# A change to a kernel

A Trainium2 kernel in raw Bass. Each change is traced through the code before it is run; then its result is given, and at the end why.

## The inputs

From the reference program:

~~~python
kernel_name = 'mk_xattn_ffn_d2_seqx_r8_a6c5c4'
~~~

The reference program's inputs, by name, type and shape:

~~~text
x: float32 [4, 256, 256]
ctx_2048: float32 [4, 256, 256]
itok_BxS_0_1023: int32 [4, 256]
mask_BxSxS2_ff0: float32 [4, 256, 256]
L0_xattn_wq: float32 [256, 256]
L0_xattn_bq: float32 [256]
L0_xattn_wk: float32 [256, 256]
L0_xattn_bk: float32 [256]
L0_xattn_wv: float32 [256, 256]
L0_xattn_bv: float32 [256]
L0_xattn_wo: float32 [256, 256]
L0_xattn_bo: float32 [256]
L0_ffn_Wg: float32 [8, 256, 256]
L0_ffn_Wu: float32 [8, 256, 256]
L0_ffn_Wd: float32 [8, 256, 256]
L0_ffn_Wr: float32 [256, 8]
L0_ffn_temperature: float32 [1]
L1_xattn_W_kvc: float32 [256, 64]
L1_xattn_W_dq: float32 [256, 96]
L1_xattn_W_uq: float32 [96, 2048]
L1_xattn_W_qr: float32 [96, 1024]
L1_xattn_W_uk: float32 [64, 2048]
L1_xattn_W_kr: float32 [64, 64]
L1_xattn_W_uv: float32 [64, 2048]
L1_xattn_W_o: float32 [2048, 256]
L1_ffn_ln1_w: float32 [256]
L1_ffn_ln2_w: float32 [256]
L1_ffn_Wq: float32 [256, 4096]
L1_ffn_Wk: float32 [256, 512]
L1_ffn_Wv: float32 [256, 512]
L1_ffn_Wo: float32 [4096, 256]
L1_ffn_Wr: float32 [256, 32]
L1_ffn_expert_bias: float32 [32]
L1_ffn_Wg: float32 [32, 256, 128]
L1_ffn_Wu: float32 [32, 256, 128]
L1_ffn_Wd: float32 [32, 128, 256]
L1_ffn_Wsg: float32 [256, 128]
L1_ffn_Wsu: float32 [256, 128]
L1_ffn_Wsd: float32 [128, 256]
~~~

## The kernel

This version passes the check below. Parts that the changes do not touch are left out, as marked.

~~~python
import math
from contextlib import ExitStack
import concourse.bass as bass
from concourse import mybir
F32 = mybir.dt.float32
F32R = mybir.dt.float32r
BF16 = mybir.dt.bfloat16
I32 = mybir.dt.int32
ALU = mybir.AluOpType
ACT = mybir.ActivationFunctionType
AX_X = mybir.AxisListType.X
P = 128
B, S, D = 4, 256, 256
TOK = B * S
NT = TOK // P
KD = D // P
# ... lines 17 to 19 left out
class Env:
# ... lines 21 to 23 left out
    def sb(self, name, shape, dt=F32, ctx=None):
        return (ctx or self.ctx).enter_context(self.nc.sbuf_tensor(name, shape, dt))
# ... lines 26 to 29 left out
    def stage(self, build, reuse=False):
# ... lines 31 to 34 left out
        with ExitStack() as self.stage_ctx:
# ... lines 36 to 38 left out
            runs, first = [], numbers[0]
            for a, b in zip(numbers, numbers[1:] + [None]):
                if b != a + 1:
                    runs.append(range(first, a + 1))
                    first = b
# ... lines 44 to 48 left out
def tokens(t):
    return slice(t * P, (t + 1) * P)
def wait_from_one(eng, sem, value):
    if value > 0:
        eng.wait_ge(sem, value)
def split3(pe, out, a, b, start, stop):
    (ah, al), (bh, bl) = a, b
    pe.matmul(out, ah, bh, start=start, stop=False, skip_group_check=True)
    pe.matmul(out, ah, bl, start=False, stop=False, skip_group_check=True)
    return pe.matmul(out, al, bh, start=False, stop=stop, skip_group_check=True)
def masked_negmax(dve, out, scores, mask, nmax):
    return dve.tensor_tensor_reduce(out, scores, mask, -1.0, LARGE, ALU.add, ALU.min, nmax)
class Group:
    def __init__(self, n, outer, inner):
        self.n, self.outer, self.inner = n, outer, inner
def pipelined(eng, outer, inner, begin, step, finish):
    begin(Group(0, 0, 0))
    for n in range(outer * inner - 1):
        cur, nxt = Group(n, n // inner, n % inner), Group(n + 1, (n + 1) // inner, (n + 1) % inner)
        step(cur, nxt, edge=nxt.inner == 0, renew=cur.inner == inner - 2 and cur.outer < outer - 1)
# ... lines 69 to 72 left out
        sb = lambda n, s, d=F32: env.sb(f"{tag}_{n}", s, d, mem)
# ... lines 74 to 151 left out
        for part in range(self.parts):
# ... lines 153 to 169 left out
def quantised_attention(env, latent):
    nc, dram, x = env.nc, env.dram, env.x
    bank = env.bank
    with ExitStack() as mem:
        sb = lambda n, s, d=F32: env.sb(f"qa_{n}", s, d, mem)
# ... lines 175 to 192 left out
        with ExitStack() as prep:
# ... lines 194 to 197 left out
            c_hi, c_lo = sp_("c_hi", [P, KD, TOK], F32R), sp_("c_lo", [P, KD, TOK], F32R)
# ... lines 199 to 325 left out
        with ExitStack() as loop:
# ... lines 327 to 332 left out
            nmax, rsum, rinv = sl("nmax", [P, 4, 2]), sl("rsum", [P, 4, 2]), sl("rinv", [P, 4, 2])
# ... lines 334 to 338 left out
            s_s, s_max, s_exp, s_inv = (sem(n) for n in ("scores_in_psum", "max_ready", "exp_ready", "row_inverse_ready"))
            s_pT, s_pTa, s_pTv = sem("pT_in_psum"), sem("pT_copied_by_scalar"), sem("pT_copied_by_vector")
            s_o, s_oc, s_oT, s_done = sem("oT_in_psum"), sem("oT_copied"), sem("o_in_psum"), sem("o_ready")
# ... lines 342 to 373 left out
            def _(act):
# ... lines 375 to 381 left out
                def exps(n):
                    for u in range(4):
                        for j in range(2):
                            act.wait_ge(s_max, 8 * n + 2 * u + j + 1)
                            act.activation(prob[:, u, j, :], prob[:, u, j, :], ACT.Exp, scale=-1.0,
                                           bias=nmax[:, u, j:j + 1], accum_out=rsum[:, u, j:j + 1]).then_inc(s_exp, 1)
# ... lines 388 to 401 left out
            def _(dve):
# ... lines 403 to 412 left out
                def maxima(n, b):
                    for u in range(4):
                        dve.wait_ge(s_s, 4 * n + u + 1)
                        for j in range(2):
                            masked_negmax(dve, prob[:, u, j, :], bank[4 + u][:, j * S:(j + 1) * S], mask[:, 2 * b + u % 2, :],
                                          nmax[:, u, j:j + 1]).then_inc(s_max, 1)
                def outputs(n):
                    for h in range(HG0):
                        if h % 2 == 0:
                            dve.wait_ge(s_o, 2 * n + h // 2 + 1)
# ... lines 423 to 428 left out
                def inverse(n):
                    dve.wait_ge(s_exp, 8 * n + 8)
                    dve.wait_ge(s_done, 2 * n + 1)
                    dve.reciprocal(rinv[:], rsum[:]).then_inc(s_inv, 1)
                def store(g):
                    dve.wait_ge(s_oT, g.n + 1)
                    dve.wait_ge(s_inv, g.n + 1)
# ... lines 436 to 464 left out
                dve.wait_ge(s_done, 2 * B * NG0 + 1)
            @block.tensor
            def _(pe):
# ... lines 468 to 476 left out
                def scores(g):
                    pe.wait_ge(s_Ta, 2 * g.n + 2)
                    pe.wait_ge(s_Tv, g.n + 1)
                    for u in range(4):
                        p, t = u // 2, u % 2
                        wait_from_one(pe, s_pTa if u % 2 == 0 else s_pTv,
                                      max(2 * g.n + u // 2 - 1, 0))
                        pe.matmul(bank[4 + u][:], qT[:, p, tokens(t)], kT[:, p].rearrange("p j n -> p (j n)"),
                                  start=True, stop=True).then_inc(s_s, 1)
                def turn_probs(n):
                    for u in range(4):
                        pe.wait_ge(s_exp, 8 * n + 2 * u + 2)
                        for k in range(2):
                            for j in range(2):
                                last = pe.transpose(pT_bank(u)[:, k, j, :], prob[:, u, j, k * P:(k + 1) * P], env.ident[:])
                        last.then_inc(s_pT, 1)
                def attend(n):
                    pe.wait_ge(s_v, 2 * n + 2)
                    pe.wait_ge(s_done, 2 * n + 1)
                    for p in range(2):
# ... lines 497 to 502 left out
                        last.then_inc(s_o, 1)
# ... lines 504 to 523 left out
        with ExitStack() as fin:
# ... lines 525 to 532 left out
            def _(act):
                for n in range(2):
                    act.wait_ge(s_oTp, n + 1)
                    act.activation(oqT[:, :, n * 512:(n + 1) * 512],
                                   bank[n][:].bitcast(BF16).rearrange("p (k q) -> p k q", k=KD), ACT.Copy).then_inc(s_oT2, 1)
# ... lines 538 to 565 left out
H1, HD1, RD = 16, 128, 64
QC, KVC = 96, 64
# ... lines 568 to 570 left out
class LatentSetup:
    def __init__(self, env, mem):
        self.e = env
        sb = lambda n, s, d=F32: env.sb(f"la_{n}", s, d, mem)
# ... lines 575 to 578 left out
        self.uvT2, self.wo = sb("uvT2", [P, H1, 2 * KVC]), sb("wo", [P, H1, D])
        self.qr = sb("qr", [QC, H1, RD])
        self.key_w = sb("key_w", [KVC, FW])
# ... lines 582 to 585 left out
        self.loads = [(self.w_kvc, "w_kvc"), (self.key_w, "key_w"), (self.key_cos, "la_cos"), (self.key_sin, "la_sin"),
                      (self.qr, "qr"), (self.w_dq, "w_dq"), (self.uqT, "uqT"), (self.ukT, "ukT"), (self.uvT2, "uvT2"),
                      (self.wo, "la_wo")]
# ... lines 589 to 592 left out
        for dst, name in self.loads:
            sp.dma_start(dst[:], self.e.dram[name]).then_inc(self.s_in, 16)
    def keep(self, mem):
        env = self.e
# ... lines 597 to 605 stand in the diff
        sem = lambda n: env.sem(f"la_{n}")
        self.kvcT = sb("kvcT", [KVC, TOK])
        self.turn_a, self.turn_b = sb("turn_a", [P, NT, RD]), sb("turn_b", [P, NT, RD])
        self.seg, self.seg_low = sb("seg", [P, NT]), sb("seg_low", [P, NT])
        self.s_bias = sem("bias_step")
        self.exact = [sb(f"exact{i}", [P, 512]) for i in range(2)]
        self.s_kvT, self.s_kvTc, self.s_key, self.s_keyc = (sem(n) for n in (
            "kv_cT_in_psum", "kv_cT_copied", "keys_in_psum", "keys_copied"))
        self.s_turn, self.s_vhi, self.s_vlo = sem("keys_turned"), sem("vals_hi_ready"), sem("vals_lo_ready")
# ... lines 615 to 621 stand in the diff
        if n < 4:
            heads = slice(4 * n, 4 * n + 4)
# ... lines 624 to 632 stand in the diff
            for k in range(KD):
                last = pe.matmul(self.bank(c)[0:KVC, :], self.w_kvc[:, k, :], self.ctxT[:, k, c * 512:(c + 1) * 512],
                                 start=k == 0, stop=k == KD - 1)
            last.then_inc(self.s_kvT, 1)
    def tensor_keys(self, pe):
        pe.wait_ge(self.s_kvTc, 2)
        for t in range(NT):
            last = pe.matmul(self.bank(2 + t // 4)[:, (t % 4) * FW:(t % 4 + 1) * FW], self.kvcT[:, tokens(t)], self.key_w[:],
# ... lines 641 to 643 left out
    def tensor_products(self, pe):
        for n in range(self.PRODUCTS):
# ... lines 646 to 649 left out
            if n < 4:
                for j in range(4):
                    h = 4 * n + j
                    last = pe.matmul(self.bank(n)[0:QC, j * KVC:(j + 1) * KVC], self.uqT[:, h, :], self.ukT[:, h, :],
# ... lines 654 to 662 stand in the diff
        act.wait_ge(self.s_in, self.n_in)
        act.activation(self.qr[:], self.qr[:], ACT.Copy, scale=LA_SCALE).then_inc(self.s_qrs, 1)
        act.wait_ge(self.s_qrs, 1)
        act.activation(self.wa_hi[:, :, KVC:], self.qr[:], ACT.Copy).then_inc(self.s_qrh, 1)
    def scalar_latent(self, act):
        for c in range(2):
            act.wait_ge(self.s_kvT, c + 1)
            act.activation(self.kvcT[:, c * 512:(c + 1) * 512], self.bank(c)[0:KVC, :], ACT.Copy).then_inc(self.s_kvTc, 1)
    def scalar_keys(self, act):
        for n in range(2):
            act.wait_ge(self.s_key, n + 1)
# ... lines 674 to 680 stand in the diff
            act.wait_ge(self.s_p, n + 1)
            if n >= 2:
                act.wait_ge(self.s_pl, n - 1)
            act.activation(exact, src, ACT.Copy, scale=scale).then_inc(self.s_pe, 1)
            act.activation(hi, src, ACT.Copy, scale=scale).then_inc(self.s_ph, 1)
# ... lines 686 to 700 left out
    def gpsimd_keys(self, pool):
        half = RD // 2
        pool.wait_ge(self.s_qrh, 1)
        pool.tensor_tensor(self.wa_lo[:, :, KVC:], self.qr[:], self.wa_hi[:, :, KVC:].bitcast(F32),
                           ALU.subtract).then_inc(self.s_qrl, 1)
        pool.wait_ge(self.s_keyc, 2)
        by_batch = lambda v: v[:].rearrange("p (b t) f -> p b t f", t=2)
        k4, a4, b4 = by_batch(self.keys), by_batch(self.turn_a), by_batch(self.turn_b)
        for t in range(2):
            cs = lambda v, lo, n: v[:, t, lo:lo + n].unsqueeze(1).broadcast_to([P, B, n])
            pool.tensor_tensor(a4[:, :, t, :], k4[:, :, t, KVC:], cs(self.key_cos, 0, RD), ALU.mult).then_inc(self.s_turn, 1)
            pool.tensor_tensor(b4[:, :, t, 0:half], k4[:, :, t, KVC + half:], cs(self.key_sin, 0, half),
# ... lines 713 to 725 stand in the diff
            pool.wait_ge(self.s_pe, n + 1)
            pool.wait_ge(self.s_ph, n + 1)
            pool.tensor_tensor(lo, exact, hi.bitcast(F32), ALU.subtract).then_inc(self.s_pl, 1)
        pool.wait_ge(self.s_pl, self.PRODUCTS)
# ... lines 730 to 733 left out
I = 128
CH = 512
NC = TOK // CH
def experts(env, tag, layer, latent=None, out=None):
    nc, dram, x = env.nc, env.dram, env.x
    E = 8 if layer == 0 else 32
# ... lines 740 to 745 left out
    with ExitStack() as mem:
        sb = lambda n, s, d=F32: env.sb(f"{tag}_{n}", s, d, mem)
# ... lines 748 to 769 left out
        if layer == 0:
            dist, zone, rank = (sb(n, [P, NT, E]) for n in ("dist", "zone", "rank"))
            in_zone_w, fallback = sb("in_zone_w", [P, NT, E]), sb("fallback", [P, NT, E])
            pairs, before = sb("pairs", [P, NT, E, E]), sb("before", [P, E, E])
# ... lines 774 to 788 left out
        Y = env.bank[0:4]
# ... lines 790 to 836 left out
        def _(pool):
# ... lines 838 to 841 left out
            pool.tensor_tensor(wr_lo[:], wr[:], wr_hi[:].bitcast(F32), ALU.subtract).then_inc(s_wr, 1)
            def lo_half(u, j, it):
# ... lines 844 to 846 left out
                pool.tensor_tensor(w_lo[j][:], stage[j][:], w_hi[j][:].bitcast(F32),
                                   ALU.subtract).then_inc(s_lo, 1)
# ... lines 849 to 859 left out
        def _(act):
# ... lines 861 to 863 left out
            act.activation(wr_hi[:], wr[:], ACT.Copy).then_inc(s_wr, 1)
            def hi_half(u, j, it, n):
# ... lines 866 to 868 left out
                act.activation(w_hi[j][:], stage[j][:], ACT.Copy).then_inc(s_hi, 1)
# ... lines 870 to 877 left out
            for c in range(NC):
                act.wait_ge(s_lg, c + 1)
                act.activation(logitT[0:32, c * CH:(c + 1) * CH], FREE[c][0:32, :], ACT.Copy).then_inc(s_lgc, 1)
# ... lines 881 to 909 left out
        def _(dve):
# ... lines 911 to 982 left out
            def unit(n):
# ... lines 984 to 994 left out
                dve.tensor_tensor(act_lo[c][:], UP[c][:], act_hi[c][:].bitcast(F32),
                                  ALU.subtract).then_inc(s_alo, 1)
# ... lines 997 to 1005 left out
        def _(pe):
# ... lines 1007 to 1044 left out
            pe.wait_ge(norm.s_lo, B)
# ... lines 1046 to 1085 left out
HG = 4
NG = H1 // HG
def latent_attention(env, setup):
    nc, x = env.nc, env.x
    keys, vals, bias, key_cos, key_sin = setup.keys, setup.vals, setup.bias, setup.key_cos, setup.key_sin
    wa_hi, wa_lo, c_hi, c_lo, w_dq = setup.wa_hi, setup.wa_lo, setup.c_hi, setup.c_lo, setup.w_dq
    with ExitStack() as mem:
        sb = lambda n, s, d=F32: env.sb(f"la_{n}", s, d, mem)
        sem = lambda n: env.sem(f"la_{n}")
        bank = env.bank
# ... lines 1096 to 1102 left out
        s_s, s_max, s_exp, s_inv, s_prob = (sem(n) for n in (
            "scores_in_psum", "max_ready", "exp_ready", "row_inverse_ready", "prob_ready"))
        s_pT, s_pTh, s_pTl = sem("pT_in_psum"), sem("pT_hi_ready"), sem("pT_lo_ready")
        s_o, s_oh, s_ol = sem("oT_in_psum"), sem("oT_hi_ready"), sem("oT_lo_ready")
        s_y, s_add = sem("y_in_psum"), sem("residual_added")
        half = RD // 2
        with ExitStack() as prep:
# ... lines 1110 to 1116 left out
            def _(pool):
                pool.wait_ge(s_wdq, 1)
                pool.tensor_tensor(w_dq_lo[:], w_dq[:], w_dq_hi[:].bitcast(F32), ALU.subtract).then_inc(s_wdq, 1)
                norm.gpsimd_rstd(pool)
            @block.scalar
            def _(act):
                act.activation(w_dq_hi[:], w_dq[:], ACT.Copy).then_inc(s_wdq, 1)
                for n in range(2):
                    act.wait_ge(s_kTp, n + 1)
                    act.activation(kT_hi[:, n * 512:(n + 1) * 512], bank[4 + n][:], ACT.Copy).then_inc(s_kTh, 1)
                norm.scalar_hi(act, bank[0:2], h_hi)
                for c in range(2):
                    act.wait_ge(s_qcp, c + 1)
                    act.activation(qcT_hi[:, c * 512:(c + 1) * 512], bank[2 + c][0:QC, :], ACT.Copy).then_inc(s_qch, 1)
            @block.vector
            def _(dve):
                norm.vector_normalise(dve)
                norm.vector_lo(dve, bank[0:2], h_hi, h_lo)
                for n in range(2):
                    dve.wait_ge(s_kTh, n + 1)
                    cols = slice(n * 512, (n + 1) * 512)
                    dve.tensor_tensor(kT_lo[:, cols], bank[4 + n][:], kT_hi[:, cols].bitcast(F32),
                                      ALU.subtract).then_inc(s_kTl, 1)
                for c in range(2):
                    dve.wait_ge(s_qch, c + 1)
                    cols = slice(c * 512, (c + 1) * 512)
                    dve.tensor_tensor(qcT_lo[:, cols], bank[2 + c][0:QC, :], qcT_hi[:, cols].bitcast(F32),
                                      ALU.subtract).then_inc(s_qcl, 1)
                dve.memset(credit[:], 0.0).then_inc(s_add, 1)
            @block.tensor
            def _(pe):
# ... lines 1148 to 1153 left out
                for c in range(2):
                    pe.wait_ge(norm.s_lo, 2 * c + 2)
                    cols = slice(c * 512, (c + 1) * 512)
                    for k in range(KD):
                        last = split3(pe, bank[2 + c][:], (w_dq_hi[:, k, :], w_dq_lo[:, k, :]),
# ... lines 1159 to 1162 left out
        sb = lambda n, s, d=F32: env.sb(f"la_{n}", s, d, mem)
        q = sb("q", [P, 2, HG, FW])
        rot_a, rot_b = sb("rot_a", [P, 2, HG, RD]), sb("rot_b", [P, 2, HG, RD])
        qT_hi, qT_lo = sb("qT_hi", [P, 2, HG, P], F32R), sb("qT_lo", [P, 2, HG, P], F32R)
# ... lines 1167 to 1179 stand in the diff
        @block.gpsimd
        def _(pool):
            def rope_sum(n, t):
                if n < B * NG:
                    pool.wait_ge(s_rot, 6 * n + 3 * t + 3)
                    pool.tensor_tensor(q[:, t, :, KVC:], rot_a[:, t], rot_b[:, t], ALU.add).then_inc(s_roped, 1)
            def normalise(n, u):
                pool.wait_ge(s_inv, 4 * n + u + 1)
                pool.tensor_tensor(prob[:, u], prob[:, u], rinv[:, u, :].unsqueeze(2).broadcast_to([P, 2, S]),
                                   ALU.mult).then_inc(s_prob, 1)
# ... lines 1190 to 1200 stand in the diff
                if n < B * NG:
                    act.wait_ge(s_q, 2 * n + t + 1)
                    act.activation(q[:, t], bank[t][:].rearrange("p (h f) -> p h f", h=HG), ACT.Copy).then_inc(s_qc, 1)
            def q_high(n):
                for t in range(2):
                    act.wait_ge(s_qT, 2 * n + t + 1)
                    act.activation(qT_hi[:, t], heads(bank[t]), ACT.Copy).then_inc(s_qTh, 1)
            def exps(n, units):
                for u in units:
                    for j in range(2):
# ... lines 1211 to 1241 stand in the diff
        def _(dve):
            def rotate(n, tiles=(0, 1)):
                for t in tiles if n < B * NG else ():
                    dve.wait_ge(s_qc, 2 * n + t + 1)
                    cs = lambda v, lo, w: v[:, t, lo:lo + w].unsqueeze(1).broadcast_to([P, HG, w])
                    q_bank = bank[t][:].rearrange("p (h f) -> p h f", h=HG)
                    dve.tensor_tensor(rot_a[:, t], q_bank[:, :, KVC:], cs(key_cos, 0, RD), ALU.mult).then_inc(s_rot, 1)
                    dve.tensor_tensor(rot_b[:, t, :, 0:half], q_bank[:, :, KVC + half:], cs(key_sin, 0, half),
                                      ALU.mult).then_inc(s_rot, 1)
                    dve.tensor_tensor(rot_b[:, t, :, half:], q_bank[:, :, KVC:KVC + half], cs(key_sin, half, half),
                                      ALU.mult).then_inc(s_rot, 1)
            def q_low(n):
                for t in range(2):
# ... lines 1255 to 1310 stand in the diff
                                   wa_lo[:].rearrange("p h f -> p (h f)")[:, bass.ts(g.inner, 512)]), True, True)
                    last.then_inc(s_q, 1)
            def turn_q(n):
                for t in range(2):
                    pe.wait_ge(s_roped, 2 * n + t + 1)
                    for h in range(HG):
                        last = pe.transpose(bank[t][:, h * P:(h + 1) * P], q[:, t, h, :], env.ident[:])
                    last.then_inc(s_qT, 1)
            def scores(g):
# ... lines 1320 to 1327 stand in the diff
                        out = bank[4 + u][:, j * S:(j + 1) * S]
# ... lines 1329 to 1337 stand in the diff
                        for j in range(2):
                            last = pe.transpose(pT_bank(u)[:, k, j, :], prob[:, u, j, k * P:(k + 1) * P], env.ident[:])
                    last.then_inc(s_pT, 1)
            def attend(g):
# ... lines 1342 to 1379 stand in the diff
NKV, REP, HD = 4, 8, 128
QKV = (REP + 2) * HD
NR = REP + 1
TURNS = [(), (0, 1), (2, 3), (4, 5), (6,), (7,)]
def grouped_attention(env):
# ... lines 1385 to 1387 left out
    bank = env.bank
    with ExitStack() as mem:
        sb = lambda n, s, d=F32: env.sb(f"ga_{n}", s, d, mem)
# ... lines 1391 to 1401 left out
        def w_high(act, g):
            act.wait_ge(s_stage, 16 * g + 16)
            for lo, w in CHUNKS:
                act.activation(w_hi[:, :, lo:lo + w], stage_w[:, :, lo:lo + w], ACT.Copy).then_inc(s_whi, 1)
        def w_low(pool, g):
            for n, (lo, w) in enumerate(CHUNKS):
                pool.wait_ge(s_whi, NCH * g + n + 1)
                pool.tensor_tensor(w_lo[:, :, lo:lo + w], stage_w[:, :, lo:lo + w], w_hi[:, :, lo:lo + w].bitcast(F32),
                                   ALU.subtract).then_inc(s_wlo, 1)
        with ExitStack() as prep:
# ... lines 1412 to 1429 left out
            def _(act):
                act.activation(env.x_in[:], x[:], ACT.Copy).then_inc(s_keep, 1)
# ... lines 1432 to 1436 left out
            def _(dve):
# ... lines 1438 to 1441 left out
                dve.wait_ge(norm.s_lo, B)
# ... lines 1443 to 1451 left out
        nmax, rsum, rinv = sb("nmax", [P, REP, 2]), sb("rsum", [P, REP, 2]), sb("rinv", [P, REP, 2])
        pT_hi, pT_lo = sb("pT_hi", [P, REP, S + P], F32R), sb("pT_lo", [P, REP, S + P], F32R)
        oT_hi, oT_lo = sb("oT_hi", [P, REP, S], F32R), sb("oT_lo", [P, REP, S], F32R)
# ... lines 1455 to 1458 left out
        s_s, s_max, s_exp, s_inv, s_prob = (sem(n) for n in (
            "scores_in_psum", "max_ready", "exp_ready", "row_inverse_ready", "prob_ready"))
        s_pT, s_pTh, s_pTl = sem("pT_in_psum"), sem("pT_hi_ready"), sem("pT_lo_ready")
        s_o, s_oh, s_ol = sem("oT_in_psum"), sem("oT_hi_ready"), sem("oT_lo_ready")
        s_y, s_add = sem("y_in_psum"), sem("residual_added")
        TILE_COLS = ((0, slice(0, P)), (1, slice(P, P + S)))
        Y = bank[7]
        TURNED = [bank[4 + h % 4] for h in range(REP)]
# ... lines 1467 to 1477 left out
        def _(pool):
            def wo_low(g):
                pool.wait_ge(s_wohi, g + 1)
                pool.tensor_tensor(wo_lo[:], stage_wo[:], wo_hi[:].bitcast(F32), ALU.subtract).then_inc(s_wolo, 1)
            def normalise(n):
                for h in range(REP):
                    pool.wait_ge(s_inv, REP * n + h + 1)
                    for t, cols in TILE_COLS:
                        pool.tensor_tensor(prob[:, h, cols], prob[:, h, cols],
                                           rinv[:, h, t:t + 1].broadcast_to([P, cols.stop - cols.start]),
                                           ALU.mult).then_inc(s_prob, 1)
            def rotate(n):
                for t in range(2):
                    pool.wait_ge(s_qc, 2 * NCH * n + NCH * t + NCH)
                    if t or n:
                        pool.wait_ge(s_rope, 2 * n + t)
                    pool.tensor_tensor(rot[:, :, half:], qkv[:, t, 0:NR * HD].rearrange("p (h f) -> p h f", h=NR)[:, :, 0:half],
                                       sin[:, t, half:].unsqueeze(1).broadcast_to([P, NR, half]),
                                       ALU.mult).then_inc(s_prot, 1)
# ... lines 1497 to 1509 left out
        def _(act):
            def wo_high(g):
                act.wait_ge(s_stwo, 16 * g + 16)
                wait_from_one(act, s_y, B * g)
                act.activation(wo_hi[:], stage_wo[:], ACT.Copy).then_inc(s_wohi, 1)
            def project(n, m):
                t, (lo, w) = m // NCH, CHUNKS[m % NCH]
                act.wait_ge(s_q, 2 * NCH * n + m + 1)
                if m == 0:
                    wait_from_one(act, s_val, 2 * n)
                act.activation(qkv[:, t, lo:lo + w], bank[m % 4][:, 0:w], ACT.Copy).then_inc(s_qc, 1)
            def pT_copy(n, h):
                act.wait_ge(s_pT, REP * n + h + 1)
                act.activation(pT_hi[:, h, :], TURNED[h][:, 0:S + P], ACT.Copy).then_inc(s_pTh, 1)
            def outputs(n):
                for p in range(4):
                    act.wait_ge(s_o, 4 * n + p + 1)
                    act.activation(oT_hi[:, 2 * p:2 * p + 2, :], bank[p][:].rearrange("p (h n) -> p h n", h=2),
                                   ACT.Copy).then_inc(s_oh, 1)
            def key_high(n):
                act.wait_ge(s_T, 5 * n + 1)
                act.activation(T_hi[:, REP, :], bank[0][:, 0:S], ACT.Copy).then_inc(s_Th, 1)
            def heads_high(n, i):
                act.wait_ge(s_T, 5 * n + i + 2)
                act.activation(T_hi[:, 2 * i:2 * i + 2, :], bank[1 - i % 2][:].rearrange("p (h n) -> p h n", h=2),
                               ACT.Copy, scale=SCALE).then_inc(s_Th, 1)
            def exps(n, heads):
                for h in heads:
                    for t, cols in TILE_COLS:
                        act.wait_ge(s_max, 2 * (REP * n + h) + t + 1)
                        act.activation(prob[:, h, cols], prob[:, h, cols], ACT.Exp, scale=-1.0,
                                       bias=nmax[:, h, t:t + 1], accum_out=rsum[:, h, t:t + 1]).then_inc(s_exp, 1)
# ... lines 1542 to 1572 left out
        def _(dve):
            def pT_low(n, heads):
                for h in heads:
                    dve.wait_ge(s_pTh, REP * n + h + 1)
                    dve.tensor_tensor(pT_lo[:, h, :], TURNED[h][:, 0:S + P], pT_hi[:, h, :].bitcast(F32),
                                      ALU.subtract).then_inc(s_pTl, 1)
# ... lines 1579 to 1589 left out
            def outputs_low(n, pairs):
                for p in pairs:
                    dve.wait_ge(s_oh, 4 * n + p + 1)
                    dve.tensor_tensor(oT_lo[:, 2 * p:2 * p + 2, :], bank[p][:].rearrange("p (h n) -> p h n", h=2),
                                      oT_hi[:, 2 * p:2 * p + 2, :].bitcast(F32), ALU.subtract).then_inc(s_ol, 1)
# ... lines 1595 to 1604 left out
            def inverse(n, h):
                dve.wait_ge(s_exp, 2 * (REP * n + h) + 2)
                dve.reciprocal(rinv[:, h, :], rsum[:, h, :]).then_inc(s_inv, 1)
            def maxima(n, heads):
                for h in heads:
                    dve.wait_ge(s_s, REP * n + h + 1)
                    for t, cols in TILE_COLS:
                        masked_negmax(dve, prob[:, h, cols], bank[4 + h % 4][:, t * S:t * S + (t + 1) * P], causal[:, (1 - t) * P:],
                                      nmax[:, h, t:t + 1]).then_inc(s_max, 1)
                    if h >= 2:
                        inverse(n, h - 2)
# ... lines 1616 to 1632 left out
            def residual(n, b):
                dve.wait_ge(s_y, n + 1)
                rows2 = x[:, bass.ds(2 * b, 2), :]
                dve.tensor_tensor(rows2, Y[:].rearrange("p (t d) -> p t d", t=2), rows2, ALU.add).then_inc(s_add, 1)
# ... lines 1637 to 1656 left out
            dve.wait_ge(s_add, B * NKV)
        @block.tensor
        def _(pe):
            def project(nxt, m):
                n = nxt.n
                t, (lo, w) = m // NCH, CHUNKS[m % NCH]
                if m < NCH:
                    pe.wait_ge(s_wlo, NCH * nxt.outer + m + 1)
                if m >= 4:
                    pe.wait_ge(s_qc, 2 * NCH * n + m - 3)
                rows = tokens(2 * nxt.inner + t)
                for k in range(KD):
                    last = split3(pe, bank[m % 4][:, 0:w], (h_hi[:, k, rows], h_lo[:, k, rows]),
                                  (w_hi[:, k, lo:lo + w], w_lo[:, k, lo:lo + w]), k == 0, k == KD - 1)
                last.then_inc(s_q, 1)
            def turn_probs(n, h):
                pe.wait_ge(s_prob, 2 * (REP * n + h) + 2)
                if h < 4:
                    pe.wait_ge(s_max, 2 * (REP * n + h + 4) + 2)
                else:
                    pe.wait_ge(s_pTl, REP * n + h - 3)
                for to, src in ((0, 0), (P, P), (S, S)):
                    last = pe.transpose(TURNED[h][:, to:to + P], prob[:, h, src:src + P], env.ident[:])
                last.then_inc(s_pT, 1)
            def attend(n, bank_free):
                pe.wait_ge(s_val, 2 * n + 2)
                for p in range(4):
                    bank_free(p)
                    pe.wait_ge(s_pTl, REP * n + (2, 4, 7, 8)[p])
                    o3 = bank[p][:].rearrange("p (h n) -> p h n", h=2)
                    heads = slice(2 * p, 2 * p + 2)
                    split3(pe, bank[p][:], (val_hi[:, 0, :], val_lo[:, 0, :]),
                           (pT_hi[:, heads, 0:S], pT_lo[:, heads, 0:S]), True, False)
                    split3(pe, o3[:, :, P:], (val_hi[:, 1, :], val_lo[:, 1, :]),
                           (pT_hi[:, heads, S:], pT_lo[:, heads, S:]), False, True).then_inc(s_o, 1)
# ... lines 1692 to 1704 left out
            def output(n, i):
                pe.wait_ge(s_ol, 4 * n + i + 1)
# ... lines 1707 to 1712 left out
            def scores(n, heads):
                for h in heads:
                    if h == 3:
                        wait_from_one(pe, s_add, n)
                    if h >= 4:
                        pe.wait_ge(s_max, 2 * (REP * n + h - 4) + 2)
                    pe.wait_ge(s_Tl, 5 * n + 2 + h // 2)
                    for t in range(2):
                        out = bank[4 + h % 4][:, t * S:(t + 1) * S]
                        last = split3(pe, out, (T_hi[:, h, tokens(t)], T_lo[:, h, tokens(t)]),
                                      (T_hi[:, REP, :], T_lo[:, REP, :]), True, True)
                    last.then_inc(s_s, 1)
# ... lines 1725 to 1741 left out
            def step(cur, nxt, edge, renew):
# ... lines 1743 to 1746 left out
                attend(cur.n, lambda p: p < 2 and pe.wait_ge(s_qc, 2 * NCH * nxt.n + 2 * NCH - 1 + p))
                pe.wait_ge(s_wolo, cur.outer + 1)
# ... lines 1749 to 1765 left out
        env.bank = [ctx.enter_context(nc.psum_tensor(f"bank{i}", [P, 512], F32)) for i in range(8)]
# ... lines 1767 to 1790 left out
def layout(i):
# ... lines 1792 to 1808 left out
    for tag, r in (("f0", i["L0_ffn_Wr"]), ("f1", i["L1_ffn_Wr"])):
        pad = np.zeros((P, KD, P), np.float32)
        pad[:, :, :r.shape[1]] = kmaj(r)
        d[f"{tag}_wr"] = pad
    d["f0_route"] = c(np.broadcast_to(i["L0_ffn_temperature"], (P, 32)))
    d["f1_route"] = c(rows(i["L1_ffn_expert_bias"]))
    d["ln2_rows"] = c(rows(i["L1_ffn_ln2_w"]))
    d["before"] = c(rows(np.tril(np.ones((8, 8), np.float32), -1)))
    d["wq_wo"] = c(np.concatenate([i[f"L0_xattn_w{n}"].reshape(2, P, D) for n in "qo"]).transpose(1, 0, 2))
    d["wkvT"] = c(np.concatenate([kmaj(i[f"L0_xattn_w{n}"].T) for n in "kv"], axis=2))
    d["l0_bias"] = c(rows(np.stack([i[f"L0_xattn_b{n}"] for n in "qkvo"])))
    d["mask"] = tok(i["mask_BxSxS2_ff0"])
    d["ctxT"] = c(i["ctx_2048"].reshape(TOK, KD, P).transpose(2, 1, 0))
    d["w_kvc"] = c(kmaj(i["L1_xattn_W_kvc"]))
    d["w_dq"] = np.zeros((P, KD, P), np.float32)
    d["w_dq"][:, :, :QC] = kmaj(i["L1_xattn_W_dq"])
# ... lines 1825 to 1831 stand in the diff
    d["la_cos"], d["la_sin"] = rotary(RD)
    d["seg"] = c(i["itok_BxS_0_1023"].reshape(NT, P).T)
    d["key_id"] = c(rows(np.arange(S, dtype=np.float32)))
    wq = kmaj(i["L1_ffn_Wq"]).reshape(P, KD, NKV, REP * HD)
    wk, wv = (kmaj(i[f"L1_ffn_W{n}"]).reshape(P, KD, NKV, HD) for n in "kv")
    d["ga_w"] = c(np.concatenate([wq, wk, wv], axis=3).transpose(2, 0, 1, 3))
    d["ga_wo"] = c(i["L1_ffn_Wo"].reshape(NKV, REP, HD, D).transpose(0, 2, 1, 3))
    d["ln1_rows"] = c(rows(i["L1_ffn_ln1_w"]))
    d["ga_cos"], d["ga_sin"] = rotary(HD)
    tri = np.where(np.tril(np.ones((P, P), bool)), 0.0, NEG)
    d["causal"] = np.concatenate([np.zeros((P, P)), tri], axis=1).astype(bf)
    return d
def rotary(width):
    import numpy as np
# ... lines 1846 to 1849 left out
        np.concatenate([a, b], axis=1).astype(np.float32).reshape(S // P, P, width).transpose(1, 0, 2))
# ... lines 1851 to 1865 left out
~~~

## The check

Each version is built for the chip and then run in the instruction-level simulator with its race detector on. The run must end, and the outputs must be finite and agree with the reference within bounds. A version can fail by a data race, a semaphore race, a deadlock, NaN or inf, wrong values, a read of memory that it has not written, or a refusal by the build. The simulator fills memory that was never written with NaN and refuses most reads of bytes that still belong to an earlier tile.

## Change 1, to the kernel above

~~~diff
--- before.py
+++ after.py
@@ -597,9 +597,9 @@
         sb = lambda n, s, d=F32: env.sb(f"la_{n}", s, d, mem)
         self.keys = sb("keys", [P, NT, FW])
         self.bias = sb("bias", [P, NT, S], BF16)
-        self.vals = sb("vals", [P, NT, 2, KVC], F32R)
+        self.vals = sb("vals", [P, NT, 2, 3 * KVC], F32R)
         self.wa_hi, self.wa_lo = sb("wa_hi", [QC, H1, FW], F32R), sb("wa_lo", [QC, H1, FW], F32R)
-        self.c_hi, self.c_lo = sb("c_hi", [P, H1, D], F32R), sb("c_lo", [P, H1, D], F32R)
+        self.c_hi, self.c_lo = sb("c_hi", [P, H1 // 2, D], F32R), sb("c_lo", [P, H1 // 2, D], F32R)
     def begin(self, mem):
         env = self.e
         sb = lambda n, s, d=F32: env.sb(f"la_{n}", s, d, mem)
@@ -615,7 +615,7 @@
         self.s_qrs, self.s_qrh, self.s_qrl = sem("qr_scaled"), sem("qr_hi_ready"), sem("qr_lo_ready")
         self.s_p, self.s_pe, self.s_ph, self.s_pl = (sem(n) for n in (
             "product_in_psum", "product_copied", "product_hi_ready", "product_lo_ready"))
-    PRODUCTS = 12
+    PRODUCTS = 8
     def bank(self, n):
         return self.e.bank[n % 4]
     def product(self, n):
@@ -624,9 +624,9 @@
             view = lambda v: v[0:QC, 0:4 * KVC].rearrange("p (h c) -> p h c", h=4)
             return view(self.bank(n)[:]), view(self.exact[n % 2][:]), self.wa_hi[:, heads, 0:KVC], \
                 self.wa_lo[:, heads, 0:KVC], LA_SCALE
-        heads = slice(2 * n - 8, 2 * n - 6)
+        pairs = slice(2 * n - 8, 2 * n - 6)
         view = lambda v: v.rearrange("p (h d) -> p h d", h=2)
-        return view(self.bank(n)[:]), view(self.exact[n % 2][:]), self.c_hi[:, heads, :], self.c_lo[:, heads, :], 1.0
+        return view(self.bank(n)[:]), view(self.exact[n % 2][:]), self.c_hi[:, pairs, :], self.c_lo[:, pairs, :], 1.0
     def tensor_latent(self, pe):
         pe.wait_ge(self.s_in, self.n_in)
         for c in range(2):
@@ -654,9 +654,10 @@
                                      start=True, stop=True)
             else:
                 for j in range(2):
-                    h = 2 * n - 8 + j
-                    last = pe.matmul(self.bank(n)[:, j * D:(j + 1) * D], self.uvT2[:, h, :], self.wo[:, h, :],
-                                     start=True, stop=True)
+                    for i in range(2):
+                        h = 2 * (2 * n - 8 + j) + i
+                        last = pe.matmul(self.bank(n)[:, j * D:(j + 1) * D], self.uvT2[:, h, :], self.wo[:, h, :],
+                                         start=i == 0, stop=i == 1)
             last.then_inc(self.s_p, 1)
         pe.wait_ge(self.s_ph, self.PRODUCTS)
     def scalar_weights(self, act):
@@ -674,7 +675,8 @@
             act.activation(self.keys[:, 4 * n:4 * n + 4, :], self.bank(2 + n)[:].rearrange("p (t f) -> p t f", t=4),
                            ACT.Copy).then_inc(self.s_keyc, 1)
         act.wait_ge(self.s_keyc, 2)
-        act.activation(self.vals[:, :, 0, :], self.keys[:, :, 0:KVC], ACT.Copy).then_inc(self.s_vhi, 1)
+        for c in (0, 2 * KVC):
+            act.activation(self.vals[:, :, 0, c:c + KVC], self.keys[:, :, 0:KVC], ACT.Copy).then_inc(self.s_vhi, 1)
     def scalar_products(self, act):
         for n in range(self.PRODUCTS):
             src, exact, hi, _, scale = self.product(n)
@@ -713,13 +715,15 @@
                                ALU.mult).then_inc(self.s_turn, 1)
             pool.tensor_tensor(b4[:, :, t, half:], k4[:, :, t, KVC:KVC + half], cs(self.key_sin, half, half),
                                ALU.mult).then_inc(self.s_turn, 1)
-        pool.wait_ge(self.s_vhi, 1)
-        pool.tensor_tensor(self.vals[:, :, 1, :], self.keys[:, :, 0:KVC], self.vals[:, :, 0, :].bitcast(F32),
-                           ALU.subtract).then_inc(self.s_vlo, 1)
+        pool.memset(self.vals[:, :, :, KVC:2 * KVC].bitcast(F32), 0.0).then_inc(self.s_vlo, 1)
+        pool.wait_ge(self.s_vhi, 2)
+        for c in (0, 2 * KVC):
+            pool.tensor_tensor(self.vals[:, :, 1, c:c + KVC], self.keys[:, :, 0:KVC],
+                               self.vals[:, :, 0, c:c + KVC].bitcast(F32), ALU.subtract).then_inc(self.s_vlo, 1)
         pool.wait_ge(self.s_turn, 6)
         pool.tensor_tensor(self.keys[:, :, KVC:], self.turn_a[:], self.turn_b[:], ALU.add).then_inc(self.s_turn, 1)
         pool.wait_ge(self.s_turn, 7)
-        pool.wait_ge(self.s_vlo, 1)
+        pool.wait_ge(self.s_vlo, 3)
     def gpsimd_products(self, pool):
         for n in range(self.PRODUCTS):
             _, exact, hi, lo, _ = self.product(n)
@@ -1167,13 +1171,13 @@
         prob = sb("prob", [P, 4, 2, S])
         nmax, rsum, rinv = sb("nmax", [P, 4, 2]), sb("rsum", [P, 4, 2]), sb("rinv", [P, 4, 2])
         pT_hi, pT_lo = sb("pT_hi", [P, 2, HG, S], F32R), sb("pT_lo", [P, 2, HG, S], F32R)
-        oT_hi, oT_lo = sb("oT_hi", [P, HG, S], F32R), sb("oT_lo", [P, HG, S], F32R)
+        oT_hi, oT_lo = sb("oT_hi", [P, 2, S], F32R), sb("oT_lo", [P, 2, S], F32R)
         block = mem.enter_context(nc.Block())
-        TURNED = (bank[3], bank[4], bank[5], bank[2])
+        TURNED = (bank[6], bank[7], bank[3], bank[2])
         Y = bank[2]
         pT_bank = lambda u: TURNED[u][:].rearrange("p (k j n) -> p k j n", k=2, j=2)
         heads = lambda tile: tile[:].rearrange("p (h n) -> p h n", h=HG)
-        oT_bank = lambda p: bank[6 + p][:].rearrange("p (h n) -> p h n", h=2)
+        oT_bank = bank[3][:].rearrange("p (h n) -> p h n", h=2)
         def pT_view(t, u):
             h, p = u // 2, u % 2
             return t[:, :, 2 * p:2 * p + 2, h * P:(h + 1) * P]
@@ -1190,11 +1194,12 @@
             for t in range(2):
                 rope_sum(0, t)
             for n in range(0, B * NG):
-                for u in range(3):
+                for u in range(2):
                     normalise(n, u)
                 rope_sum(n + 1, 0)
+                normalise(n, 2)
+                rope_sum(n + 1, 1)
                 normalise(n, 3)
-                rope_sum(n + 1, 1)
         @block.scalar
         def _(act):
             def q_copy(n, t):
@@ -1211,31 +1216,33 @@
                         act.wait_ge(s_max, 8 * n + 2 * u + j + 1)
                         act.activation(prob[:, u, j, :], prob[:, u, j, :], ACT.Exp, scale=-1.0,
                                        bias=nmax[:, u, j:j + 1], accum_out=rsum[:, u, j:j + 1]).then_inc(s_exp, 1)
-            def pT_high(n):
-                for u in range(4):
+            def pT_high(n, units):
+                for u in units:
                     act.wait_ge(s_pT, 4 * n + u + 1)
                     act.activation(pT_view(pT_hi, u), pT_bank(u), ACT.Copy).then_inc(s_pTh, 1)
             def outputs_high(n):
-                for p in range(2):
-                    act.wait_ge(s_o, 2 * n + p + 1)
-                    act.activation(oT_hi[:, 2 * p:2 * p + 2, :], oT_bank(p), ACT.Copy).then_inc(s_oh, 1)
+                act.wait_ge(s_o, n + 1)
+                act.activation(oT_hi[:], oT_bank, ACT.Copy).then_inc(s_oh, 1)
             def softmaxed(n):
-                exps(n, (0, 1, 2))
+                exps(n, (0, 1))
                 q_copy(n + 1, 0)
+                exps(n, (2,))
+                if n:
+                    outputs_high(n - 1)
+                q_copy(n + 1, 1)
                 exps(n, (3,))
-                q_copy(n + 1, 1)
+                pT_high(n, (0, 1))
             def begin(first):
                 q_copy(0, 0)
                 q_copy(0, 1)
                 q_high(0)
                 softmaxed(0)
             def step(cur, nxt, edge, renew):
-                pT_high(cur.n)
                 q_high(nxt.n)
-                outputs_high(cur.n)
+                pT_high(cur.n, (2, 3))
                 softmaxed(nxt.n)
             def finish(last):
-                pT_high(last.n)
+                pT_high(last.n, (2, 3))
                 outputs_high(last.n)
             pipelined(act, B, NG, begin, step, finish)
         @block.vector
@@ -1255,56 +1262,58 @@
                     dve.wait_ge(s_qTh, 2 * n + t + 1)
                     dve.tensor_tensor(qT_lo[:, t], heads(bank[t]), qT_hi[:, t].bitcast(F32),
                                       ALU.subtract).then_inc(s_qTl, 1)
+            def inverse(n, u):
+                dve.wait_ge(s_exp, 8 * n + 2 * u + 2)
+                dve.reciprocal(rinv[:, u, :], rsum[:, u, :]).then_inc(s_inv, 1)
             def maxima(n, b):
-                def inverse(u):
-                    dve.wait_ge(s_exp, 8 * n + 2 * u + 2)
-                    dve.reciprocal(rinv[:, u, :], rsum[:, u, :]).then_inc(s_inv, 1)
                 for u in range(4):
                     dve.wait_ge(s_s, 4 * n + u + 1)
                     for j in range(2):
                         masked_negmax(dve, prob[:, u, j, :], bank[4 + u][:, j * S:(j + 1) * S], bias[:, 2 * b + u // 2, :],
                                       nmax[:, u, j:j + 1]).then_inc(s_max, 1)
                     if u >= 2:
-                        inverse(u - 2)
-                inverse(2)
-                inverse(3)
-            def pT_low(n):
-                for u in range(4):
+                        inverse(n, u - 2)
+            def pT_low(n, units):
+                for u in units:
                     dve.wait_ge(s_pTh, 4 * n + u + 1)
                     dve.tensor_tensor(pT_view(pT_lo, u), pT_bank(u), pT_view(pT_hi, u).bitcast(F32),
                                       ALU.subtract).then_inc(s_pTl, 1)
             def outputs_low(n):
-                for p in range(2):
-                    dve.wait_ge(s_oh, 2 * n + p + 1)
-                    dve.tensor_tensor(oT_lo[:, 2 * p:2 * p + 2, :], oT_bank(p), oT_hi[:, 2 * p:2 * p + 2, :].bitcast(F32),
-                                      ALU.subtract).then_inc(s_ol, 1)
+                dve.wait_ge(s_oh, n + 1)
+                dve.tensor_tensor(oT_lo[:], oT_bank, oT_hi[:].bitcast(F32), ALU.subtract).then_inc(s_ol, 1)
             def residual(n, b):
                 dve.wait_ge(s_y, n + 1)
                 rows2 = x[:, bass.ds(2 * b, 2), :]
                 dve.tensor_tensor(rows2, Y[:].rearrange("p (t d) -> p t d", t=2), rows2, ALU.add).then_inc(s_add, 1)
+            def softmaxed(n):
+                maxima(n, n // NG)
+                rotate(n + 1, (0,))
+                inverse(n, 2)
+                if n:
+                    outputs_low(n - 1)
+                rotate(n + 1, (1,))
+                inverse(n, 3)
+                if n:
+                    residual(n - 1, (n - 1) // NG)
+                pT_low(n, (0, 1))
             def begin(first):
                 rotate(0)
                 q_low(0)
-                maxima(0, 0)
-                rotate(1)
+                softmaxed(0)
             def step(cur, nxt, edge, renew):
-                pT_low(cur.n)
                 q_low(nxt.n)
-                outputs_low(cur.n)
-                maxima(nxt.n, nxt.outer)
-                rotate(nxt.n + 1, (0,))
-                residual(cur.n, cur.outer)
-                rotate(nxt.n + 1, (1,))
+                pT_low(cur.n, (2, 3))
+                softmaxed(nxt.n)
             def finish(last):
-                pT_low(last.n)
+                pT_low(last.n, (2, 3))
                 outputs_low(last.n)
                 residual(last.n, last.outer)
             pipelined(dve, B, NG, begin, step, finish)
             dve.wait_ge(s_add, B * NG + 1)
         @block.tensor
         def _(pe):
-            def project(g):
-                for t in range(2):
+            def project(g, tiles=(0, 1)):
+                for t in tiles:
                     rows = tokens(2 * g.outer + t)
                     last = split3(pe, bank[t][:], (qcT_hi[:, rows], qcT_lo[:, rows]),
                                   (wa_hi[:].rearrange("p h f -> p (h f)")[:, bass.ts(g.inner, 512)],
@@ -1320,8 +1329,8 @@
                 cols = bass.ts(g.outer, S)
                 for u in range(4):
                     t, p = u // 2, u % 2
-                    if u == 2:
-                        wait_from_one(pe, s_ol, 2 * g.n)
+                    if u >= 2 and g.n:
+                        pe.wait_ge(s_pTl, 4 * g.n - 5 + u)
                     pe.wait_ge(s_qTl, 2 * g.n + t + 1)
                     for j in range(2):
                         h = 2 * p + j
@@ -1329,9 +1338,11 @@
                         last = split3(pe, out, (qT_hi[:, t, h, :], qT_lo[:, t, h, :]),
                                       (kT_hi[:, cols], kT_lo[:, cols]), True, True)
                     last.then_inc(s_s, 1)
-            def turn_probs(n):
-                for u in range(4):
+            def turn_probs(n, units):
+                for u in units:
                     pe.wait_ge(s_prob, 4 * n + u + 1)
+                    if u < 2:
+                        pe.wait_ge(s_max, 8 * n + 6 + 2 * u)
                     if TURNED[u] is Y:
                         pe.wait_ge(s_add, n + 1)
                     for k in range(2):
@@ -1342,38 +1353,44 @@
                 for p in range(2):
                     pe.wait_ge(s_pTl, 4 * g.n + 3 + p)
                     for k in range(2):
-                        for part in (pT_hi, pT_lo):
-                            last = pe.matmul(bank[6 + p][:], vals[:, 2 * g.outer + k].rearrange("p a c -> p (a c)"),
-                                             part[:, k, 2 * p:2 * p + 2, :].rearrange("p h n -> p (h n)"),
-                                             start=k == 0 and part is pT_hi, stop=k == 1 and part is pT_lo)
-                    last.then_inc(s_o, 1)
+                        for j in range(2):
+                            v_hi, v_lo = (vals[:, 2 * g.outer + k, a, j * KVC:(j + 2) * KVC] for a in range(2))
+                            h = 2 * p + j
+                            last = split3(pe, oT_bank[:, p, :], (v_hi, v_lo), (pT_hi[:, k, h, :], pT_lo[:, k, h, :]),
+                                          k == 0 and j == 0, k == 1 and j == 1)
+                last.then_inc(s_o, 1)
             def output(g):
-                pe.wait_ge(s_ol, 2 * g.n + 2)
+                pe.wait_ge(s_ol, g.n + 1)
                 for t in range(2):
-                    for h in range(HG):
-                        head = bass.ds(g.inner * HG * D + h * D, D)
-                        last = split3(pe, Y[:, t * D:(t + 1) * D], (oT_hi[:, h, tokens(t)], oT_lo[:, h, tokens(t)]),
-                                      (c_hi[:].rearrange("p h d -> p (h d)")[:, head],
-                                       c_lo[:].rearrange("p h d -> p (h d)")[:, head]), h == 0, h == HG - 1)
+                    for p in range(2):
+                        pair = g.inner * (HG // 2) + p
+                        last = split3(pe, Y[:, t * D:(t + 1) * D], (oT_hi[:, p, tokens(t)], oT_lo[:, p, tokens(t)]),
+                                      (c_hi[:, pair, :], c_lo[:, pair, :]), p == 0, p == 1)
                 last.then_inc(s_y, 1)
-            def project_after(g):
-                n = g.n + 1
-                if n < B * NG:
-                    project(Group(n, n // NG, n % NG))
+            def after(g):
+                return Group(g.n + 1, (g.n + 1) // NG, (g.n + 1) % NG)
             def begin(first):
                 project(first)
                 turn_q(0)
                 scores(first)
-                project_after(first)
+                project(after(first))
+                turn_probs(0, (0, 1))
+                turn_q(1)
+                turn_probs(0, (2, 3))
             def step(cur, nxt, edge, renew):
-                turn_probs(cur.n)
-                turn_q(nxt.n)
+                more = nxt.n + 1 < B * NG
+                scores(nxt)
+                if more:
+                    project(after(nxt), (0,))
                 attend(cur)
-                scores(nxt)
-                project_after(nxt)
+                if more:
+                    project(after(nxt), (1,))
+                turn_probs(nxt.n, (0, 1))
                 output(cur)
+                if more:
+                    turn_q(nxt.n + 1)
+                turn_probs(nxt.n, (2, 3))
             def finish(last):
-                turn_probs(last.n)
                 attend(last)
                 output(last)
             pipelined(pe, B, NG, begin, step, finish)
@@ -1825,7 +1842,8 @@
     d["uqT"] = c(i["L1_xattn_W_uq"].reshape(QC, H1, HD1).transpose(2, 1, 0))
     d["ukT"] = c(i["L1_xattn_W_uk"].reshape(KVC, H1, HD1).transpose(2, 1, 0))
     uvT = i["L1_xattn_W_uv"].reshape(KVC, H1, HD1).transpose(2, 1, 0)
-    d["uvT2"] = c(np.concatenate([uvT, uvT], axis=2))
+    d["uvT2"] = np.zeros((P, H1, 2 * KVC), np.float32)
+    d["uvT2"][:, 0::2, :KVC], d["uvT2"][:, 1::2, KVC:] = uvT[:, 0::2], uvT[:, 1::2]
     d["la_wo"] = c(i["L1_xattn_W_o"].reshape(H1, HD1, D).transpose(1, 0, 2))
     d["qr"] = c(i["L1_xattn_W_qr"].reshape(QC, H1, RD))
     d["key_w"] = c(np.concatenate([np.eye(KVC, dtype=np.float32), i["L1_xattn_W_kr"]], axis=1))
~~~

### Trace

1. The hunks in order.
- `keep`: `vals` becomes [P, NT, 2, 192]; `c_hi`/`c_lo` get 8 slots instead of 16.
- `PRODUCTS` goes from 12 to 8; `product` and `tensor_products` pair heads.
- `scalar_keys` and `gpsimd_keys`: two hi copies, a memset, two lo subtracts, with s_vhi counting to 2 and s_vlo to 3.
- `latent_attention`: `oT_hi`/`oT_lo` become [P, 2, S]; `TURNED` is (6, 7, 3, 2); `oT_bank` is bank 3; Y stays bank 2.
- Pool, scalar, vector and tensor loops are reordered and their waits on s_max, s_pTl, s_o, s_oh, s_ol change.
- `layout`: `uvT2` is zero padded.

2. Space. `vals` grows from 4096 to 12288 bytes per partition. `c_hi` and `c_lo` fall from 16384 to 8192 each, and `oT_hi` and `oT_lo` from 4096 to 2048 each. The net is a reduction.

3. Weight products. For n = 4, `pairs` is 0:2; for n = 7 it is 6:8, inside 8. With `h = 2 * (2 * n - 8 + j) + i`, n = 4 covers heads 0..3 and n = 7 covers 12..15. `start=i == 0, stop=i == 1` accumulates two heads. `uvT2` puts even heads in columns 0:64 and odd heads in 64:128, zeros elsewhere, so rows 0:64 of a pair hold the even head's product and 64:128 the odd one's. Are two groups in one bank a problem? j = 0 closes before j = 1 starts; the Trainium skill's PSUM page says a start clears bits and not data, so j = 0's columns survive. The loops use `self.PRODUCTS`, and the `s_pe`, `s_ph` and `s_pl` counts are per product. The bank reuse waits of `tensor_products` are partly left out.

4. Values. `for c in (0, 2 * KVC)` writes columns 0:64 and 128:192; `vals[:, :, :, KVC:2 * KVC].bitcast(F32)` is zeroed for both halves. So all 192 columns are written before use. s_vlo gets 1 + 2 = 3, matched by `pool.wait_ge(self.s_vlo, 3)`; s_vhi gets 2, matched by `wait_ge(self.s_vhi, 2)`. The memset and the copies touch disjoint columns. Could the F32 memset feeding an F32R matmul be refused? Zero has the same bits either way, and no printed line or skill page gives such a rule; the Trainium skill does not say how the builder treats it. This stays a small open risk.

5. Attend's arithmetic. For j = 0 the stationary slice is 0:128, which is [v, 0]; for j = 1 it is 64:192, [0, v]. Both accumulate into `oT_bank[:, p, :]`, so rows 0:64 hold head 2p and 64:128 head 2p+1. This matches `c_hi[:, pair, :]` with `pair = g.inner * (HG // 2) + p`. The start is at k = j = 0 only, and p = 0 finishes before p = 1 clears bank 3's bits. The product of both low halves is now dropped, as `split3` does everywhere else.

6. Banks 4 to 7. `turn_probs(n, (0, 1))` writes bank 6 after `s_max >= 8n+6`, which is three units of maxima, and bank 7 after 8n+8, which is all four. The next `scores` writes banks 4 and 5 later on the PE queue, so the 8n+8 wait also covers their readers. For bank 6, `4 * g.n - 5 + u` with n = 1, u = 2 gives 1, the first `pT_low` of n = 0; u = 3 gives 2. At n = 15 they are 57 and 58, units 0 and 1 of n = 14. The vector read follows the scalar read through s_pTh, so both readers are covered. The removed s_ol wait guarded the old oT banks 6 and 7, which no longer hold oT.

7. Bank 3. `attend(n)` writes it after `s_pTl >= 4n+3`, which covers unit 2's read. `turn_probs(n+1, (2, 3))` writes it after `output(n)`, which waited on `s_ol >= n+1`; that is the last read of oT.

8. Bank 2. `output(n)` follows `attend(n)`'s wait on 4n+4, so unit 3's turned copy is read. `turn_probs(n, 3)` waits on `s_add >= n+1`: 1 from the credit memset at n = 0, and residual(n-1) after that. At n = 15 it needs 16, the memset plus 15 residuals.

9. Banks 0 and 1. `project(after(nxt), (0,))` comes after `scores(nxt)`, whose s_qTl waits cover `q_low` on both tiles. `turn_q(n+1)` waits on s_roped, behind s_rot, behind s_qc, so copy and rotation reads are done. `q_copy(n+1, t)` overwrites q only after s_q, which the PE raises after `turn_q(n)`; the tensor engine page states that matmuls complete in program order.

10. SBUF reuse. `prob` of n+1 is written after s_s, and `scores(n+1)` follows `turn_probs(n, (2, 3))`. Could `pT_high(n+1, (0, 1))` overwrite pT while `attend(n)` reads it? It waits on s_pT of `turn_probs(n+1)`, issued after `attend(n)` on the PE. `oT_hi` of n is written after s_o of attend(n), which follows `output(n-1)`. `nmax` is rewritten after all four inverses waited on s_exp. `rinv` is rewritten after s_prob was observed by the PE before the next scores.

11. Deadlock, middle step with nxt = 5. PE: scores(5), project(6) tile 0, attend(4), project(6) tile 1, turn_probs(5, 0 and 1), output(4), turn_q(6), turn_probs(5, 2 and 3). Scalar: q_high(5), pT_high(4, 2 and 3), exps 0 and 1, q_copy(6, 0), exps 2, outputs_high(4), q_copy(6, 1), exps 3, pT_high(5, 0 and 1). Vector follows the same order, with rotate(6, 1) before inverse(5, 3). Pool does normalise 0 and 1, rope 0, normalise 2, rope 1, normalise 3, and s_inv comes in order 0 to 3. attend(4) needs pT_low(4, 3), ahead of softmaxed(5). turn_q(6) needs both ropes, and neither needs normalise 3. residual(4) needs output(4), which needs outputs_low(4), earlier on vector. No cycle appears.

12. Ends. In `begin`, turn_q(1) needs rope_sum(1, 1), fed by project(1); n = 0 skips the residual and the outputs. At nxt.n = 15 `more` is false, and the n = 16 copies, rotations and ropes are guarded. `finish` consumes turn_probs(15, 2 and 3), issued in the last step. s_add ends at 17, matching `B * NG + 1`.

13. Weighing. Each reuse traced has a closing wait, and the pairing algebra agrees across setup and use. The riskiest new access is the shared bank 3, closed by `pe.wait_ge(s_ol, g.n + 1)` and the s_pTl waits in `attend`. What remains is the F32 memset into F32R storage and the unseen lines. The forecast is a pass.

Verdict before the run: it passes the check (chance of passing: 80 in 100).

### Result

The version passed the check. It also gave the right result on a Trainium2 chip.

## Why change 1 passed

A near version failed with a data race:

~~~text
PsumBankConflict: PSUM bank conflict (core 0): Activation READ(bank3) and the earlier PE WRITE(bank3) both use PSUM bank 3, partitions 0-31, and nothing orders them: the earlier instruction is PE instruction #1688 and engine Activation is only synchronized with PE instructions through #1676.
Prior Instruction I-6164 :  PE Matmult out=[dt.float32@bank3_set+256:[[512, 128], [1, 256]]] in=[dt.float32r@la_pT_hi_set+1792:[[2048, 128], [1, 256]], dt.float32r@la_vals_set+640:[[3072, 128], [1, 128]]] start_tensor_calc=False stop_tensor_calc=True tile_size=(128, 128) tile_position=(0, 0)  update:S[la_oT_in_psum]++1
[cut]
~~~

From that version to this one (the hunks that bear on the fault; 5 others are left out):

~~~diff
--- before.py
+++ after.py
@@ -1174,9 +1174,9 @@
         oT_hi, oT_lo = sb("oT_hi", [P, 2, S], F32R), sb("oT_lo", [P, 2, S], F32R)
         block = mem.enter_context(nc.Block())
-        TURNED = (bank[3], bank[6], bank[7], bank[2])
+        TURNED = (bank[6], bank[7], bank[3], bank[2])
         Y = bank[2]
         pT_bank = lambda u: TURNED[u][:].rearrange("p (k j n) -> p k j n", k=2, j=2)
         heads = lambda tile: tile[:].rearrange("p (h n) -> p h n", h=HG)
-        oT_bank = lambda p: bank[3][:, p * S:(p + 1) * S]
+        oT_bank = bank[3][:].rearrange("p (h n) -> p h n", h=2)
         def pT_view(t, u):
             h, p = u // 2, u % 2
@@ -1216,20 +1217,20 @@
                         act.activation(prob[:, u, j, :], prob[:, u, j, :], ACT.Exp, scale=-1.0,
                                        bias=nmax[:, u, j:j + 1], accum_out=rsum[:, u, j:j + 1]).then_inc(s_exp, 1)
-            def pT_high(n):
-                for u in range(4):
+            def pT_high(n, units):
+                for u in units:
                     act.wait_ge(s_pT, 4 * n + u + 1)
                     act.activation(pT_view(pT_hi, u), pT_bank(u), ACT.Copy).then_inc(s_pTh, 1)
-            def outputs_high(n, p):
-                act.wait_ge(s_o, 2 * n + p + 1)
-                act.activation(oT_hi[:, p, :], oT_bank(p), ACT.Copy).then_inc(s_oh, 1)
+            def outputs_high(n):
+                act.wait_ge(s_o, n + 1)
+                act.activation(oT_hi[:], oT_bank, ACT.Copy).then_inc(s_oh, 1)
             def softmaxed(n):
-                exps(n, (0, 1, 2))
+                exps(n, (0, 1))
                 q_copy(n + 1, 0)
+                exps(n, (2,))
                 if n:
-                    outputs_high(n - 1, 0)
+                    outputs_high(n - 1)
+                q_copy(n + 1, 1)
                 exps(n, (3,))
-                if n:
-                    outputs_high(n - 1, 1)
-                q_copy(n + 1, 1)
+                pT_high(n, (0, 1))
             def begin(first):
                 q_copy(0, 0)
@@ -1355,34 +1357,39 @@
                             v_hi, v_lo = (vals[:, 2 * g.outer + k, a, j * KVC:(j + 2) * KVC] for a in range(2))
                             h = 2 * p + j
-                            last = split3(pe, oT_bank(p), (v_hi, v_lo), (pT_hi[:, k, h, :], pT_lo[:, k, h, :]),
+                            last = split3(pe, oT_bank[:, p, :], (v_hi, v_lo), (pT_hi[:, k, h, :], pT_lo[:, k, h, :]),
                                           k == 0 and j == 0, k == 1 and j == 1)
-                    last.then_inc(s_o, 1)
+                last.then_inc(s_o, 1)
             def output(g):
-                for p in range(2):
-                    pe.wait_ge(s_ol, 2 * g.n + p + 1)
-                    pair = g.inner * (HG // 2) + p
-                    for t in range(2):
+                pe.wait_ge(s_ol, g.n + 1)
+                for t in range(2):
+                    for p in range(2):
+                        pair = g.inner * (HG // 2) + p
                         last = split3(pe, Y[:, t * D:(t + 1) * D], (oT_hi[:, p, tokens(t)], oT_lo[:, p, tokens(t)]),
-                                      (c_hi[:, pair, :], c_lo[:, pair, :]), p == 0 and t == 0, p == 1)
+                                      (c_hi[:, pair, :], c_lo[:, pair, :]), p == 0, p == 1)
                 last.then_inc(s_y, 1)
-            def project_after(g, tiles=(0, 1)):
-                n = g.n + 1
-                if n < B * NG:
-                    project(Group(n, n // NG, n % NG), tiles)
+            def after(g):
+                return Group(g.n + 1, (g.n + 1) // NG, (g.n + 1) % NG)
             def begin(first):
                 project(first)
                 turn_q(0)
                 scores(first)
-                project_after(first)
+                project(after(first))
+                turn_probs(0, (0, 1))
+                turn_q(1)
+                turn_probs(0, (2, 3))
             def step(cur, nxt, edge, renew):
-                turn_probs(cur.n)
-                turn_q(nxt.n)
+                more = nxt.n + 1 < B * NG
                 scores(nxt)
-                project_after(nxt, (0,))
+                if more:
+                    project(after(nxt), (0,))
                 attend(cur)
-                project_after(nxt, (1,))
+                if more:
+                    project(after(nxt), (1,))
+                turn_probs(nxt.n, (0, 1))
                 output(cur)
+                if more:
+                    turn_q(nxt.n + 1)
+                turn_probs(nxt.n, (2, 3))
             def finish(last):
-                turn_probs(last.n)
                 attend(last)
                 output(last)
~~~

The easiest place to break is bank 3, which holds both head pairs of oT. `attend` writes half p = 0, then half p = 1, and Activation copies them out.

The line that keeps it right is `last.then_inc(s_o, 1)`, now outside the `p` loop. It fires once, after all 24 matmuls, and `act.wait_ge(s_o, n + 1)` comes before one copy of the whole bank.

The near version incremented `s_o` once per `p`, and `outputs_high(n, p)` waited on `2 * n + p + 1`. Its `oT_bank(p)` was `bank[3][:, p * S:(p + 1) * S]`. So the p = 0 copy could run while PE wrote p = 1 in the same bank.

The message fits. PE #1688 writes `bank3_set+256`, the p = 1 half, and updates `la_oT_in_psum`. Activation is ordered only through #1676, which is 12 matmuls earlier: one `p` is 2 × 2 × 3. The reader is likely `outputs_high` with p = 0, as the message names only its engine and bank.

The rule comes from the message and the Trainium skill's PSUM page: two engines may not access one bank and quadrant at once, even at disjoint columns. What the near version does on a chip is not shown here.

The trace in hindsight. The forecast was right. All steps check out true.

Step 7 decides bank 3's hand-back to PE, through `s_pTl` and `s_ol`. The direction that failed in the near version, PE's write before Activation's read, gets only step 10's passing words "after s_o of attend(n)". Step 13 names bank 3 as riskiest but closes it without the single `s_o` increment, so the decisive line is not given its weight.

The result settles step 4's doubt: the F32 memset into `vals`, later read as F32R, was accepted by the build and gave right values on a chip. It also settles step 3's left-out bank waits, on which that step partly rested, as far as the simulated and chip runs show.

To carry over. When two accumulated halves are packed into the same quadrants of one PSUM bank and another engine copies them out, check that the count for which the first copy waits is reached only after the last matmul into that bank, not after the first half, unless PE waits for the first half's reads before it writes the second half.
